# A change to a kernel

A Trainium2 kernel in raw Bass. Each change is traced through the code before it is run; then its result is given, and at the end why.

## The inputs

From the reference program:

~~~python
kernel_name = 'mk_decoder_preln_d2_seqx_r8_617a9c'
~~~

The reference program's inputs, by name, type and shape:

~~~text
x: float32 [8, 256, 128]
ctx_1024: float32 [8, 256, 128]
mask_SxS2_ik0: int32 [256, 256]
L0_attn_A_real: float32 [128]
L0_attn_A_imag: float32 [128]
L0_attn_B: float32 [128, 128]
L0_attn_C: float32 [128, 128]
L0_xattn_Wq: float32 [128, 128]
L0_xattn_bq: float32 [128]
L0_xattn_Wk: float32 [128, 128]
L0_xattn_bk: float32 [128]
L0_xattn_Wv: float32 [128, 128]
L0_xattn_bv: float32 [128]
L0_xattn_Wo: float32 [128, 128]
L0_xattn_bo: float32 [128]
L0_ffn_Wg: float32 [128, 128]
L0_ffn_bg: float32 [128]
L0_ffn_We: float32 [8, 128, 128]
L0_ffn_be: float32 [8, 128]
L1_attn_bv_q: float32 [128]
L1_attn_bv_k: float32 [128]
L1_attn_bv_v: float32 [128]
L1_xattn_Wq: float32 [128, 128]
L1_xattn_bq: float32 [128]
L1_xattn_Wk: float32 [128, 128]
L1_xattn_bk: float32 [128]
L1_xattn_Wv: float32 [128, 128]
L1_xattn_bv: float32 [128]
L1_xattn_Wo: float32 [128, 128]
L1_xattn_bo: float32 [128]
L1_ffn_Wg: float32 [8, 128]
L1_ffn_W1: float32 [8, 256, 128]
L1_ffn_W2: float32 [8, 128, 256]
L1_ffn_W3: float32 [8, 256, 128]
~~~

## The kernel

This version passes the check below. Parts that the changes do not touch are left out, as marked.

~~~python
from contextlib import ExitStack
import concourse.bass as bass
from concourse import mybir
ALU = mybir.AluOpType
ACT = mybir.ActivationFunctionType
AX = mybir.AxisListType
F32 = mybir.dt.float32
BF16 = mybir.dt.bfloat16
I32 = mybir.dt.int32
U32 = mybir.dt.uint32
P = 128
B, S, D = 8, 256, 128
NT = B * S // P
H, HD = 16, 8
E = 8
HID = 256
CAP = B * S // E
LANES = 4
ROUNDS = B // LANES
NLN = 6
SCALE = 1.0 / float(HD) ** 0.5
BIG = -1.0e30
DT = 0.01
SPLITS = 6
MROW = SPLITS * HD
KROWS = MROW + 3
NTILE = 16
NQUAD = 4
def decoder(nc, a, out):
    ctx = ExitStack()
    with ctx:
        def sb(name, shape, dt=F32):
            return ctx.enter_context(nc.sbuf_tensor(name, shape, dt))
        def sem(name):
            return ctx.enter_context(nc.semaphore(name))
        def lanes(name, shape, dt=F32):
            return [sb(f"{name}{p}", shape, dt) for p in range(LANES)]
        def bank(name):
            return ctx.enter_context(nc.psum_tensor(name, [P, 512], F32))
# ... lines 40 to 45 left out
        work_ps = lane_ps + quad_ps
        value_ps = st_ps + score_ps
        def out_ps(p):
            return lane_ps[p % 2] if p < LANES - 1 else score_ps[0]
# ... lines 50 to 61 left out
        WQ, WK, WV, WO, SB, SC = 0, 2, 4, 6, 8, 9
# ... lines 63 to 66 left out
        cols = sb("cols", [P, 12])
        CQ, CK, CAR, CAI, CSQ, CSK = 0, 2, 4, 5, 6, 7
# ... lines 69 to 82 left out
        sv = sb("sv", [P, 32])
        x_all = sb("x_all", [P, NT, D])
        z6 = sb("z6", [P, NT, D])
        nat = z6[:, 0:10, :]
        stat = lanes("stat", [P, 2, 6])
        mv = lanes("mv", [P, 2, 2])
        rstd = lanes("rstd", [P, 6])
        z = lanes("z", [P, 2, D])
        zT = lanes("zT", [P, S])
        probs_all = sb("probs_all", [P, 16, S])
        probs = [probs_all[:, 2 * i:2 * i + 2, :] for i in range(8)]
        zm = [probs_all[:, 0:E, :], probs_all[:, E:2 * E, :]]
        wa = [probs_all[:, 4 * p:4 * p + 2, :] for p in range(LANES)]
        ga = [probs_all[:, 4 * p + 2:4 * p + 4, :] for p in range(LANES)]
        ha = wa
        ytmp = lanes("ytmp", [P, S])
        parts = lanes("parts", [P, 3, S], BF16)
        rest = lanes("rest", [P, S])
# ... lines 101 to 144 left out
        U, M, F, DB = (uthr[:, i:i + 1] for i in range(4))
# ... lines 146 to 155 left out
        def dram(name, shape, dt):
            return nc.dram_tensor(name, shape, dt, kind="Internal").ap()
# ... lines 158 to 163 left out
        act_setup, dve_setup = sem("act_setup"), sem("dve_setup")
        setup_ps, setup_act, setup_dve = sem("setup_ps"), sem("setup_act"), sem("setup_dve")
        dve_chain = sem("dve_chain")
        tab_sq, tab_pow = sem("tab_sq"), sem("tab_pow")
        ctx_ld = [sem(f"ctx_ld{p}") for p in range(LANES)]
        ctxT_psum, ctxT_ready = sem("ctxT_psum"), sem("ctxT_ready")
        k_psum, k_split = sem("k_psum"), sem("k_split")
        v_psum, v_ready = sem("v_psum"), sem("v_ready")
        mv_psum, mv_ready = sem("mv_psum"), sem("mv_ready")
        k_stored = [sem(f"k_stored{p}") for p in range(LANES)]
        k_stacked = [sem(f"k_stacked{p}") for p in range(LANES)]
        ln_stats, ln_rstd, z_ready = sem("ln_stats"), sem("ln_rstd"), sem("z_ready")
        zT_psum, zT_ready = sem("zT_psum"), sem("zT_ready")
# ... lines 177 to 179 left out
        q_stored = [sem(f"q_stored{p}") for p in range(LANES)]
# ... lines 181 to 210 left out
        def nth(r, p, n=1, k=None):
            return (LANES * r + p) * n + (n if k is None else k)
        def nth_ln(r, i, p):
            return r * NLN * LANES + i * LANES + p + 1
        def nth_zp(r, i, p):
            return r * (NLN - 1) * LANES + i * LANES + p + 1
        def y_no(r, i, p):
            return (r * 5 + i) * LANES + p + 1
        def tile_no(r, l, p, u):
            return ((r * 2 + l) * LANES + p) * NTILE + u
        def wait(eng, s, v):
            if isinstance(v, int) and v <= 0:
                return
            eng.wait_ge(s, v)
        def head_at(h):
            return 64 * (h // 8), h % 8
        def xs(r, p):
            return x_all[:, bass.ds(2 * (LANES * r + p), 2), :] if not isinstance(r, int) else \
                x_all[:, 2 * (LANES * r + p):2 * (LANES * r + p) + 2, :]
        def z6s(r, p):
            t = 2 * (LANES * r + p)
            return z6[:, bass.ds(t, 2), :] if not isinstance(r, int) else z6[:, t:t + 2, :]
        def rounds(eng, body):
            body(0)
            for r in range(1, ROUNDS):
                body(r)
        turn = [([nat[:, i, :] for i in range(4 * j, 4 * j + 4)], wT[:, 4 * j:4 * j + 4, :]) for j in range(2)]
        turn.append(([nat[:, 8, :], nat[:, 9, :]], wT[:, 8:10, :]))
        for src, dst in ((w1n, w1T), (w3n, w3T)):
# ... lines 240 to 242 left out
        NSMALL = 3
        N_SMALL = 15 + 4 + 6 + 4
        POOL_SETUP = 34 + 7 * LANES
        NTURN = len(turn)
        @block.sync
        def _(sp):
# ... lines 249 to 272 left out
            K_PARTS, Q_PARTS = ((0, 0, 0), (1, 1), (2,)), ((0, 1, 2), (0, 1), (0,))
            def store_parts(p, scr, plan, s):
                slot = 0
                for run in plan:
                    n = len(run)
                    src = parts[p][:, run[0]:run[0] + 1, :].to_broadcast([P, n, S]) if run[0] == run[-1] else \
                        parts[p][:, 0:n, :]
                    sp.dma_start(scr[slot:slot + n].rearrange("s p n -> p s n"), src).then_inc(s, 16)
                    slot += n
            def load_stack(dst, scr, s):
                rows_ = scr.rearrange("s (d e t) n -> e (s d) t n", d=HD, e=2)
                for e in range(2):
                    sp.dma_start(dst[64 * e:64 * e + MROW, :, :], rows_[e]).then_inc(s, 16)
            def stack_q(r, l, p):
                sp.wait_ge(q_stored[p], 16 * 3 * (2 * r + l + 1))
                load_stack(qst[p], qscr[p], q_stacked[p])
            def body(r):
                for p in range(LANES):
                    if r > 0:
                        sp.wait_ge(y_psum, y_no(r - 1, 3, p))
                    sp.dma_start(ctx_in[p][:, :, :],
                                 a["ctx_1024"][LANES * r + p].rearrange("(t p) d -> p t d", p=P)).then_inc(ctx_ld[p], 16)
                for l in range(2):
                    for p in range(LANES):
                        sp.wait_ge(k_split, nth(r, p) + l * LANES + r * LANES)
                        store_parts(p, kscr[l][p], K_PARTS, k_stored[p])
                    for p in range(LANES):
                        sp.wait_ge(k_stored[p], 16 * 3 * (2 * r + l + 1))
                        load_stack(kst[l][p], kscr[l][p], k_stacked[p])
                for l in range(2):
                    for p in range(LANES):
                        sp.wait_ge(q_split, nth(r, p) + l * LANES + r * LANES)
                        store_parts(p, qscr[p], Q_PARTS, q_stored[p])
                        if p > 0:
                            stack_q(r, l, p - 1)
                    stack_q(r, l, LANES - 1)
                    for p in range(LANES):
                        sp.wait_ge(m_split, nth(r, p) + l * LANES + r * LANES)
                        sp.dma_start(mscr[p], mparts[p][:, :, :]).then_inc(m_stored[p], 16)
                        sp.wait_ge(m_stored[p], 16 * (2 * r + l + 1))
                        for e in range(2):
                            sp.dma_start(qst[p][64 * e + MROW:64 * e + KROWS, :, :],
                                         mscr[p][8 * e:8 * e + 8].rearrange("t j n -> j t n")).then_inc(m_stacked[p], 16)
# ... lines 316 to 323 left out
        def _(pool):
            n = [0]
            def step(ins):
                n[0] += 1
                ins.then_inc(pool_step, 1)
                pool.wait_ge(pool_step, n[0])
# ... lines 330 to 367 left out
                step(pool.memset(rstd[p][:, 4:6], -0.5))
            pool.memset(rdec[:, :], 1.0).then_inc(pool_const, 1)
            pool.wait_ge(tab_sq, 1)
            pool.tensor_tensor(sv[:, 12:13], sv[:, 10:11], sv[:, 11:12], ALU.pow).then_inc(tab_pow, 1)
            def norm(r, i, p):
                pool.wait_ge(ln_stats, nth_ln(r, i, p))
                step(pool.tensor_scalar(rstd[p][:, 0:2], mv[p][:, :, 1], 1e-5, None, ALU.add))
                pool.tensor_tensor(rstd[p][:, 2:4], rstd[p][:, 0:2], rstd[p][:, 4:6], ALU.pow).then_inc(ln_rstd, 1)
            def body(r):
                for i in range(NLN):
                    for p in range(LANES):
                        norm(r, i, p)
                    if i == 0:
                        for p in range(LANES):
                            pool.wait_ge(scan_done, nth(r, p))
                            pool.tensor_tensor(ha[p][:, 0, :], ga[p][:, 0, :], t1[:, :], ALU.mult)
                            pool.tensor_tensor(ha[p][:, 1, :], ga[p][:, 1, :], t2[:, :], ALU.mult).then_inc(h_ready, 1)
            rounds(pool, body)
            pool.wait_ge(rows_out, 32)
            for k in range(2 * E):
# ... lines 388 to 404 left out
        def _(act):
            def copy(o, i):
                return act.activation(o, i, ACT.Copy)
# ... lines 408 to 411 left out
            for i in range(0, NTURN, 2):
                act.wait_ge(setup_ps, i + 1)
                n = len(turn[i][0]) * P
                src, dst = banks[i % 6][:, 0:n].rearrange("p (k n) -> p k n", n=P), turn[i][1]
                if i == 0:
                    src = src.rearrange("p k (h d) -> p k h d", d=HD)
                    dst = dst.rearrange("p k (d h) -> p k h d", d=HD)
                copy(dst, src).then_inc(setup_act, 1)
            def zt(r, i, p):
                act.wait_ge(zT_psum, nth_zp(r, i, p))
                copy(zT[p][:, :], work_ps[p][:, 0:S]).then_inc(zT_ready, 1)
            def exps(r, l, p, v):
                n = tile_no(r, l, p, v)
                act.wait_ge(st_psum, n + 1)
                wait(act, pv_done, (n // 4 if isinstance(n, int) else quad_no(r, l, p, v // 4)) - 1)
                act.activation(probs[v % 8][:, :, :], st_ps[v % 2][:, :], ACT.Exp, scale=SCALE).then_inc(exp_done, 1)
            def quad_no(r, l, p, q):
                return ((r * 2 + l) * LANES + p) * NQUAD + q
            def evac(r, l, p, q):
                n = quad_no(r, l, p, q)
                act.wait_ge(pv_done, n + 1)
                wait(act, t_psum, n - 1)
                copy(oT[q % 2][:, :], quad_ps[q % 2][:, 0:S]).then_inc(o_evac, 1)
            def turned_out(r, l, p):
                act.wait_ge(attT_psum, r * 2 * LANES + l * LANES + p + 1)
                copy(attT[p], out_ps(p)[:, 0:S]).then_inc(attT_ready, 1)
            def body(r):
                for p in range(LANES):
                    act.wait_ge(ctxT_psum, nth(r, p))
                    copy(ctxT[p][:, :], work_ps[p][:, 0:S]).then_inc(ctxT_ready, 1)
                for l in range(2):
                    for p in range(LANES):
                        act.wait_ge(v_psum, r * 2 * LANES + l * LANES + p + 1)
                        copy(vx[l][p][:, :, :, 0:HD],
                             value_ps[p][:, 0:S].rearrange("p (t h d) -> p t h d", h=H, d=HD)).then_inc(v_ready, 1)
                for p in range(LANES):
                    act.wait_ge(mv_psum, nth(r, p))
                    copy(mvx[p][:, :, :, :], value_ps[p][:, 0:2 * H * 9]).then_inc(mv_ready, 1)
                for p in range(LANES):
                    zt(r, 0, p)
                for l in range(2):
                    if l == 1:
                        for p in range(LANES):
                            zt(r, 2, p)
                        for p in range(LANES):
                            act.wait_ge(lg_psum, nth(r, p))
                            copy(lexp[p][:, :, :], work_ps[p][:, S:2 * S]).then_inc(lg_copied, 1)
                        for p in range(LANES):
                            act.wait_ge(lg_max, nth(r, p))
                            for t in range(2):
                                ins = act.activation(th[p][:, P * t:P * t + P], lexp[p][:, t, :], ACT.Exp,
                                                     bias=lmax[p][:, 2 + t:3 + t], accum_out=lmax[p][:, 4 + t:5 + t])
                            ins.then_inc(lg_exp, 1)
                        for p in range(LANES):
                            act.wait_ge(hotT_psum, nth(r, p))
                            copy(hotT[p][:, :], work_ps[p][0:E, 0:S])
                            copy(hotTb[p][:, :], work_ps[p][0:E, 0:S]).then_inc(hotT_ready, 1)
                        for p in range(LANES):
                            act.wait_ge(zT_psum, nth_zp(r, 3, p))
                            act.activation(kb[p][:, :], work_ps[p][:, 0:S], ACT.Sign).then_inc(sign_ready, 1)
                        for p in range(LANES):
                            act.wait_ge(sg_psum, nth(r, p))
                            act.activation(th[p][:, :], work_ps[p][:, 0:384], ACT.Tanh,
                                           scale=2.0 / float(D) ** 0.5).then_inc(tanh_done, 1)
                    for p in range(LANES):
                        zt(r, 1 + 3 * l, p)
                    for p in range(LANES):
                        if l == 1:
                            act.wait_ge(m_neg, nth(r, p))
                            act.activation(emx[p][:, :, :], emx[p][:, :, :], ACT.Exp).then_inc(emx_ready, 1)
                        for q in range(NQUAD):
                            for i in range(4):
                                exps(r, l, p, 4 * q + i)
                            if q == 0 and p > 0:
                                turned_out(r, l, p - 1)
                            if q >= 1:
                                evac(r, l, p, q - 1)
                        evac(r, l, p, NQUAD - 1)
                    turned_out(r, l, LANES - 1)
            rounds(act, body)
            for j in range(4):
                act.wait_ge(zT6_psum, j + 1)
                copy(zT6[:, 4 * j:4 * j + 4, :], banks[j][:, :]).then_inc(zT6_ready, 1)
            act.wait_ge(nm_ready, 1)
            act.activation(ex[:, :], sc[:, :], ACT.Exp, bias=g[:, 2:3]).then_inc(gate_exp, 1)
            for e in range(E):
                act.wait_ge(xgT_psum, e + 1)
                copy(xgT[:, 2 * e:2 * e + 2, :], lane_ps[e % 2][:, 0:S]).then_inc(xgT_ready, 1)
                act.wait_ge(ws_psum, e + 1)
                act.activation(wslot[:, 2 * e:2 * e + 2], lane_ps[e % 2][:, S:S + 2], ACT.Exp,
                               bias=nm8[:, e:e + 1]).then_inc(wslot_ready, 1)
            for e in range(E):
                act.wait_ge(up_psum, e + 1)
# ... lines 505 to 508 left out
        def _(pe):
# ... lines 510 to 536 left out
            def quad_no(r, l, p, q):
                return ((r * 2 + l) * LANES + p) * NQUAD + q
            def zt(r, i, p):
                pe.wait_ge(z_ready, nth_ln(r, i, p))
                for t in range(2):
                    ins = tr(work_ps[p][:, P * t:P * t + P], z[p][:, t, :], ident[:, :])
                ins.then_inc(zT_psum, 1)
            def score_tile(r, l, p, u):
                n = tile_no(r, l, p, u)
                if u == 0:
                    pe.wait_ge(q_stacked[p], 16 * 2 * (2 * r + l + 1))
                    if l == 0:
                        pe.wait_ge(k_stacked[p], 16 * 4 * (r + 1))
                wait(pe, s_maxed, n - 1)
                qt, pair = u // 8, u % 8
                for i in range(2):
                    r0, t = head_at(2 * pair + i)
                    ins = mm(score_ps[u % 2][:, S * i:S * i + S], qst[p][r0:r0 + MROW, t, P * qt:P * qt + P],
                             kst[l][p][r0:r0 + MROW, t, :], start=True, stop=True)
                ins.then_inc(s_psum, 1)
            def st_tile(r, l, p, v):
                n = tile_no(r, l, p, v)
                if v == 0:
                    pe.wait_ge(m_stacked[p], 16 * 2 * (2 * r + l + 1))
                wait(pe, exp_done, n - 1)
                pair, kt = v // 2, v % 2
                if l == 1:
                    mm(st_ps[v % 2][:, :], identb[:, :], mbias[:, kt, :].unsqueeze(1).to_broadcast([P, 2, S]),
                       start=True, stop=False)
                for i in range(2):
                    r0, t = head_at(2 * pair + i)
                    ins = mm(st_ps[v % 2][:, S * i:S * i + S], kst[l][p][r0:r0 + KROWS, t, P * kt:P * kt + P],
                             qst[p][r0:r0 + KROWS, t, :], start=(l == 0), stop=(l == 0 or i == 1))
                ins.then_inc(st_psum, 1)
            def values(r, l, p, q):
                n = quad_no(r, l, p, q)
                pe.wait_ge(exp_done, 4 * n + 4)
                if p == 0 and q == 0:
                    pe.wait_ge(q_split, (2 * r + l) * LANES + LANES)
                wait(pe, norm_done, n - 1)
                for kt in range(2):
                    for j in range(4):
                        h = 4 * q + j
                        ins = mm(quad_ps[q % 2][32 * j:32 * j + 9, 0:S], vx[l][p][:, kt, h, :],
                                 probs[(4 * q + 2 * (j // 2) + kt) % 8][:, j % 2, :], start=(kt == 0), stop=(kt == 1),
                                 skip_group_check=True)
                ins.then_inc(pv_done, 1)
            def turn_out(r, l, p, q):
                n = quad_no(r, l, p, q)
                pe.wait_ge(o_evac, n + 1)
                for t in range(2):
                    ins = tr(quad_ps[q % 2][:, S + P * t:S + P * t + P], oT[q % 2][:, P * t:P * t + P], ident[:, :])
                ins.then_inc(t_psum, 1)
            def project(ps, lhs, w, brow, done):
                for t in range(2):
                    y = ps[:, S + P * t:S + P * t + P]
                    mm(y, ones[0:1, :], rows[0:1, brow, :], start=True, stop=False)
                    ins = mm(y, lhs[:, P * t:P * t + P], w, start=False, stop=True)
                ins.then_inc(done, 1)
            def body(r):
                for p in range(LANES):
                    wait(pe, z_ready, nth_ln(r - 1, NLN - 1, p) if not isinstance(r, int) or r > 0 else 0)
                    pe.wait_ge(ctx_ld[p], 16 * (r + 1))
                    for t in range(2):
                        ins = tr(work_ps[p][:, P * t:P * t + P], ctx_in[p][:, t, :], ident[:, :])
                    ins.then_inc(ctxT_psum, 1)
                for l in range(2):
                    for p in range(LANES):
                        if l == 0:
                            pe.wait_ge(ctxT_ready, nth(r, p))
                        else:
                            pe.wait_ge(k_split, r * 2 * LANES + p + 1)
                            pe.wait_ge(v_ready, r * 2 * LANES + p + 1)
                        mm(work_ps[p][:, S:2 * S], wT[:, WK + l, :], ctxT[p], start=True, stop=True).then_inc(k_psum, 1)
                        for t in range(2):
                            v = value_ps[p][:, P * t:P * t + P]
                            mm(v, ones[0:1, :], rows[0:1, l, :], start=True, stop=False)
                            ins = mm(v, ctxT[p][:, P * t:P * t + P], wT[:, WV + l, :], start=False, stop=True)
                        ins.then_inc(v_psum, 1)
                for p in range(LANES):
                    pe.wait_ge(v_ready, r * 2 * LANES + LANES + p + 1)
                    pe.wait_ge(k_split, r * 2 * LANES + LANES + p + 1)
                    for qt in range(2):
                        for kt in range(2):
                            ins = mm(value_ps[p][:, 144 * qt:144 * qt + 144].rearrange("p (h d) -> p h d", d=9),
                                     mbar[:, kt, P * qt:P * qt + P], vx[1][p][:, kt, :, 0:9], start=(kt == 0), stop=(kt == 1))
                    ins.then_inc(mv_psum, 1)
                for p in range(LANES):
                    pe.wait_ge(mv_ready, nth(r, p))
                    zt(r, 0, p)
                for p in range(LANES):
                    pe.wait_ge(zT_ready, nth_zt(r, 0, p))
                    mm(work_ps[p][:, S:2 * S], wT[:, SB, :], zT[p][:, :], start=True, stop=True).then_inc(w_psum, 1)
                for p in range(LANES):
                    pe.wait_ge(h_ready, nth(r, p))
                    for t in range(2):
                        for i in range(2):
                            ins = mm(work_ps[p][:, S + P * t:S + P * t + P], ha[p][:, i, P * t:P * t + P], wT[:, SC, :],
                                     start=(i == 0), stop=(i == 1))
                    ins.then_inc(y_psum, 1)
                for l in range(2):
                    if l == 1:
                        ffn(r)
                        sign_attention(r)
                    for p in range(LANES):
                        zt(r, 1 + 3 * l, p)
                    for p in range(LANES):
                        pe.wait_ge(zT_ready, nth_zt(r, 1 + 3 * l, p))
                        mm(work_ps[p][:, S:2 * S], wT[:, WQ + l, :], zT[p][:, :], start=True, stop=True).then_inc(q_psum, 1)
                    for u in range(NTILE):
                        score_tile(r, l, 0, u)
                    maxima(r, l, 0)
                    for p in range(LANES):
                        attend(r, l, p)
            def nth_zt(r, i, p):
                return r * (NLN - 2) * LANES + (i - (1 if i > 3 else 0)) * LANES + p + 1
            def maxima(r, l, p):
                pe.wait_ge(s_maxed, tile_no(r, l, p, NTILE - 1) + 1)
                for t in range(2):
                    ins = tr(lane_ps[p % 2][0:H, P * t:P * t + P], mx[p][:, t, :], ident[:, :])
                ins.then_inc(mT_psum, 1)
            def turn_attention(r, l, p):
                pe.wait_ge(norm_done, quad_no(r, l, p, NQUAD - 1) + 1)
                for t in range(2):
                    ins = tr(out_ps(p)[:, P * t:P * t + P], att[p][:, t, :], ident[:, :])
                ins.then_inc(attT_psum, 1)
            def project_attention(r, l, p):
                pe.wait_ge(attT_ready, r * 2 * LANES + l * LANES + p + 1)
                project(out_ps(p), attT[p], wT[:, WO + l, :], 2 + l, y_psum)
            def attend(r, l, p):
                for q in range(NQUAD):
                    for i in range(4):
                        st_tile(r, l, p, 4 * q + i)
                        if p + 1 < LANES:
                            score_tile(r, l, p + 1, 4 * q + i)
                    if q == 0 and p > 0:
                        turn_attention(r, l, p - 1)
                    if q >= 1:
                        values(r, l, p, q - 1)
                    if q == 1 and p > 0:
                        project_attention(r, l, p - 1)
                    if q >= 2:
                        turn_out(r, l, p, q - 2)
                if p + 1 < LANES:
                    maxima(r, l, p + 1)
                values(r, l, p, NQUAD - 1)
                turn_out(r, l, p, NQUAD - 2)
                turn_out(r, l, p, NQUAD - 1)
                if p == LANES - 1:
                    turn_attention(r, l, p)
                    project_attention(r, l, p)
# ... lines 688 to 710 left out
            def spread(r, p):
                pe.wait_ge(hotT_ready, nth(r, p))
                for e in range(E):
                    if p > 0 and e % 2 == 0:
                        pe.wait_ge(zm_ready, nth(r, p - 1, E // 2, e // 2 + 1))
                    ins = mm(banks[e // 2][:, S * (e % 2):S * (e % 2) + S], selb[:, e, :], hotTb[p],
                             start=True, stop=True)
                    if e % 2 == 1:
                        ins.then_inc(bc_psum, 1)
            def sign_attention(r):
                for p in range(LANES):
                    zt(r, 3, p)
                for p in range(LANES):
                    pe.wait_ge(qb_ready, nth(r, p))
                    mm(work_ps[p][:, 0:S], kb[p][:, 0:P], qb[p][:, :], start=True, stop=True)
                    mm(work_ps[p][:, S:S + P], kb[p][:, P:S], qb[p][:, P:S], start=True, stop=True).then_inc(sg_psum, 1)
                for p in range(LANES):
                    pe.wait_ge(aw_ready, nth(r, p))
                    mm(work_ps[p][:, S:S + P], aw[p][:, 0:P], z[p][:, 0, :], start=True, stop=True)
                    mm(work_ps[p][:, S + P:2 * S], aw[p][:, P:S], z[p][:, 0, :], start=True, stop=False)
                    mm(work_ps[p][:, S + P:2 * S], aw[p][:, S:384], z[p][:, 1, :], start=False, stop=True).then_inc(y_psum, 1)
# ... lines 732 to 765 left out
            def down(e):
                pe.wait_ge(hT_ready, e + 1)
                if e >= 2:
                    pe.wait_ge(y_ready, e - 1)
                for i in range(2):
                    for t in range(2):
                        ins = mm(quad_ps[e % 2][:, P * i:P * i + P], hT[e % 2][:, t, P * i:P * i + P],
                                 w2T[:, 2 * e + t, :], start=(t == 0), stop=(t == 1))
                ins.then_inc(down_psum, 1)
# ... lines 775 to 801 left out
        def _(dve):
            n = [0]
            def link(ins):
                n[0] += 1
                ins.then_inc(dve_chain, 1)
                dve.wait_ge(dve_chain, n[0])
# ... lines 808 to 872 left out
            dve.wait_ge(dve_setup, 2)
            dve.wait_ge(ld_x, 16)
            def quad_no(r, l, p, q):
                return ((r * 2 + l) * LANES + p) * NQUAD + q
            def norm_stats(r, i, p):
                x = xs(r, p)
                dve.bn_stats(stat[p][:, 0, :], x[:, 0, :])
                link(dve.bn_stats(stat[p][:, 1, :], x[:, 1, :]))
                dve.bn_aggr(mv[p][:, 0, :], stat[p][:, 0, :])
                dve.bn_aggr(mv[p][:, 1, :], stat[p][:, 1, :]).then_inc(ln_stats, 1)
            def norm_apply(r, i, p):
                x = xs(r, p)
                o = z6s(r, p) if i == NLN - 1 else z[p]
                dve.wait_ge(ln_rstd, nth_ln(r, i, p))
                for t in range(2):
                    ins = ts(o[:, t, :], x[:, t, :], mv[p][:, t, 0:1], rstd[p][:, 2 + t:3 + t], ALU.subtract, ALU.mult)
                ins.then_inc(z_ready, 1)
            def residual(r, i, p, ps):
                dve.wait_ge(y_psum, y_no(r, i, p))
                link(tt(xs(r, p), xs(r, p), ps[:, S:2 * S].rearrange("p (t d) -> p t d", t=2), ALU.add))
            def split(p, src, bias, done):
                link(ts(parts[p][:, 0, :], src, bias, None, ALU.add))
                link(stt(rest[p][:, :], src, bias, parts[p][:, 0, :], ALU.add, ALU.subtract))
                link(dve.tensor_copy(parts[p][:, 1, :], rest[p][:, :]))
                tt(parts[p][:, 2, :], rest[p][:, :], parts[p][:, 1, :], ALU.subtract).then_inc(done, 1)
            def maximum(r, l, p, u):
                k = tile_no(r, l, p, u)
                qt, pair = u // 8, u % 8
                dve.wait_ge(s_psum, k + 1)
                s2 = score_ps[u % 2][:, :].rearrange("p (i k) -> p i k", i=2)
                if l == 0:
                    dve.tensor_reduce(mx[p][:, qt, 2 * pair:2 * pair + 2], s2, AX.X, ALU.max).then_inc(s_maxed, 1)
                else:
                    for i in range(2):
                        h = 2 * pair + i
                        ins = dve.tensor_tensor_reduce(junk[p][u % 2][:, i, :], s2[:, i, :], mask[:, qt, :], 1.0, -3.0e38,
                                                       ALU.mult, ALU.max, mx[p][:, qt, h:h + 1])
                    ins.then_inc(s_maxed, 1)
            def split_max(r, l, p):
                if l == 1:
                    dve.wait_ge(s_maxed, tile_no(r, l, p, NTILE - 1) + 1)
                    ts(emx[p][:, :, :], mx[p][:, :, :], -SCALE, -1.0e-9, ALU.mult, ALU.min).then_inc(m_neg, 1)
                dve.wait_ge(mT_psum, r * 2 * LANES + l * LANES + p + 1)
                src = lane_ps[p % 2][0:H, 0:S]
                link(ts(mparts[p][:, 0, :], src, -1.0, None, ALU.mult))
                link(stt(mrest[p][:, :], src, -1.0, mparts[p][:, 0, :], ALU.mult, ALU.subtract))
                link(dve.tensor_copy(mparts[p][:, 1, :], mrest[p][:, :]))
                tt(mparts[p][:, 2, :], mrest[p][:, :], mparts[p][:, 1, :], ALU.subtract).then_inc(m_split, 1)
            def normalise(r, l, p, q):
                k = quad_no(r, l, p, q)
                dve.wait_ge(t_psum, k + 1)
                wait(dve, norm_done, k - 1)
                onum, orec = onums[q % 2], orecs[q % 2]
                t4 = quad_ps[q % 2][:, S:2 * S].rearrange("p (t j c) -> p t j c", t=2, j=4)
                num, den = t4[:, :, :, 0:HD], t4[:, :, :, HD]
                if l == 1:
                    dve.wait_ge(emx_ready, nth(r, p))
                    link(tt(onum[:, :, :, :], mvx[p][:, :, 4 * q:4 * q + 4, :],
                            emx[p][:, :, 4 * q:4 * q + 4].unsqueeze(3).to_broadcast([P, 2, 4, 9]), ALU.mult))
                    link(tt(onum[:, :, :, :], t4[:, :, :, 0:9], onum[:, :, :, :], ALU.add))
                    num, den = onum[:, :, :, 0:HD], onum[:, :, :, HD]
                link(dve.reciprocal(orec[:, :, :], den))
                tt(att[p][:, :, 32 * q:32 * q + 32].rearrange("p t (j d) -> p t j d", d=HD), num,
                   orec[:, :, :].unsqueeze(3).to_broadcast([P, 2, 4, HD]), ALU.mult).then_inc(norm_done, 1)
            def attention(r, l):
                for p in range(LANES):
                    if l == 0:
                        dve.wait_ge(k_stored[p], 16 * 3 * (2 * r + 2))
                    else:
                        dve.wait_ge(q_stored[p], 16 * 3 * (2 * r + 1))
                    dve.wait_ge(q_psum, r * 2 * LANES + l * LANES + p + 1)
                    split(p, work_ps[p][:, S:2 * S], cols[:, CQ + l:CQ + l + 1], q_split)
                for u in range(NTILE):
                    maximum(r, l, 0, u)
                split_max(r, l, 0)
                for p in range(LANES - 1):
                    if p > 0:
                        normalise(r, l, p - 1, 2)
                        normalise(r, l, p - 1, 3)
                    for q in range(NQUAD):
                        for i in range(4):
                            maximum(r, l, p + 1, 4 * q + i)
                        if q == 2 and p > 0:
                            residual(r, 1 + 3 * l, p - 1, out_ps(p - 1))
                        if q >= 2:
                            normalise(r, l, p, q - 2)
                    split_max(r, l, p + 1)
                last, ln = LANES - 1, 2 + 3 * l
                normalise(r, l, last - 1, 2)
                normalise(r, l, last - 1, 3)
                residual(r, 1 + 3 * l, last - 1, out_ps(last - 1))
                normalise(r, l, last, 0)
                norm_stats(r, ln, 0)
                norm_stats(r, ln, 1)
                normalise(r, l, last, 1)
                norm_apply(r, ln, 0)
                norm_stats(r, ln, 2)
                normalise(r, l, last, 2)
                norm_apply(r, ln, 1)
                norm_apply(r, ln, 2)
                normalise(r, l, last, 3)
                residual(r, 1 + 3 * l, last, out_ps(last))
                norm_stats(r, ln, last)
                norm_apply(r, ln, last)
            def hashed_ffn(r):
                for p in range(LANES):
                    lg = lexp[p]
                    dve.wait_ge(lg_copied, nth(r, p))
                    link(dve.tensor_reduce(lmax[p][:, 0:2], lg[:, :, :], AX.X, ALU.max))
                    ts(lmax[p][:, 2:4], lmax[p][:, 0:2], -1.0, None, ALU.mult).then_inc(lg_max, 1)
                    for t in range(2):
                        ins = stt(rest[p][:, P * t:P * t + P], lg[:, t, :], lmax[p][:, t:t + 1], iota_rev[:, :],
                                  ALU.is_ge, ALU.mult)
                    link(ins)
                    link(dve.tensor_reduce(stat[p][:, 0, 0:2], rest[p][:, :].rearrange("p (t d) -> p t d", t=2),
                                           AX.X, ALU.max))
                    for t in range(2):
                        ins = ts(ytmp[p][:, P * t:P * t + P], iota_rev[:, :], stat[p][:, 0, t:t + 1], None, ALU.is_equal)
                    link(ins)
                    dve.tensor_reduce(hot[p][:, :, :], ytmp[p][:, :].rearrange("p (t g e) -> p t e g", t=2, e=E),
                                      AX.X, ALU.max).then_inc(hot_ready, 1)
                def select(p):
                    dve.wait_ge(lg_exp, nth(r, p))
                    dve.reciprocal(lmax[p][:, 6:8], lmax[p][:, 4:6])
                    for j in range(E // 2):
                        dve.wait_ge(bc_psum, nth(r, p, E // 2, j + 1))
                        if j == 0 and p >= 2:
                            dve.wait_ge(y_psum, y_no(r, 2, p - 2))
                        tt(zm[p % 2][:, 2 * j:2 * j + 2, :], zT[p][:, :].unsqueeze(1).to_broadcast([P, 2, S]),
                           banks[j][:, :].rearrange("p (i k) -> p i k", i=2), ALU.mult).then_inc(zm_ready, 1)
                def finish(p):
                    dve.wait_ge(y_psum, y_no(r, 2, p))
                    for t in range(2):
                        ins = ts(ytmp[p][:, P * t:P * t + P], work_ps[p][:, S + P * t:S + P * t + P], 0.0,
                                 lmax[p][:, 6 + t:7 + t], ALU.max, ALU.mult)
                    link(ins)
                    link(tt(xs(r, p), xs(r, p), ytmp[p][:, :].rearrange("p (t d) -> p t d", t=2), ALU.add))
                    norm_stats(r, 3, p)
                for p in range(LANES):
                    select(p)
                    if p > 0:
                        finish(p - 1)
                finish(LANES - 1)
            def sign_attention(r):
                for p in range(LANES):
                    norm_apply(r, 3, p)
                for p in range(LANES):
                    dve.wait_ge(sign_ready, nth(r, p))
                    ts(qb[p][:, :], kb[p][:, :], sgn[:, 2:3], None, ALU.mult).then_inc(qb_ready, 1)
                for p in range(LANES):
                    dve.wait_ge(tanh_done, nth(r, p))
                    stt(aw[p][:, :], th[p][:, :], 1.0, halfmask[:, :], ALU.add, ALU.mult).then_inc(aw_ready, 1)
                for p in range(LANES):
                    dve.wait_ge(y_psum, y_no(r, 3, p))
                    link(tt(ytmp[p][:, :].rearrange("p (t d) -> p t d", t=2),
                            work_ps[p][:, S:2 * S].rearrange("p (t d) -> p t d", t=2),
                            svb[:, :].unsqueeze(1).to_broadcast([P, 2, P]), ALU.mult))
                    link(tt(xs(r, p), xs(r, p), ytmp[p][:, :].rearrange("p (t d) -> p t d", t=2), ALU.add))
                    norm_stats(r, 4, p)
                for p in range(LANES):
                    norm_apply(r, 4, p)
            def body(r):
                for p in range(LANES):
                    norm_stats(r, 0, p)
                for l in range(2):
                    for p in range(LANES):
                        dve.wait_ge(k_psum, r * 2 * LANES + l * LANES + p + 1)
                        if l == 0:
                            wait(dve, q_stored[p], 16 * 3 * 2 * r)
                        else:
                            dve.wait_ge(k_stored[p], 16 * 3 * (2 * r + 1))
                        split(p, work_ps[p][:, S:2 * S], cols[:, CK + l:CK + l + 1], k_split)
                    if l == 0:
                        for p in range(LANES):
                            norm_apply(r, 0, p)
                for p in range(LANES):
                    dve.wait_ge(w_psum, nth(r, p))
                    tt(wa[p][:, 0, :], work_ps[p][:, S:2 * S], er[:, :], ALU.mult)
                    link(tt(wa[p][:, 1, :], work_ps[p][:, S:2 * S], esin[:, :], ALU.mult))
                    for i in range(2):
                        ins = dve.tensor_tensor_scan(ga[p][:, i, :], rdec[:, :], wa[p][:, i, :], 0.0, ALU.mult, ALU.add)
                    ins.then_inc(scan_done, 1)
                for p in range(LANES):
                    residual(r, 0, p, work_ps[p])
                    norm_stats(r, 1, p)
                for p in range(LANES):
                    norm_apply(r, 1, p)
                attention(r, 0)
                hashed_ffn(r)
                sign_attention(r)
                attention(r, 1)
            rounds(dve, body)
            dve.wait_ge(gate_psum, 1)
# ... lines 1066 to 1069 left out
            ts(m8[0:1, P:2 * P].rearrange("p (c e) -> p c e", e=E), m8[0:1, 0:E].unsqueeze(1).to_broadcast([1, NT, E]),
               -1.0, None, ALU.mult).then_inc(m8_ready, 1)
            dve.wait_ge(mbc_psum, 1)
            dve.tensor_copy(nm8[:, :], t_ps[:, 136:136 + E])
            dve.tensor_copy(g[:, 2:3], t_ps[:, 128:129]).then_inc(nm_ready, 1)
            room = float(CAP) - 0.5
            def count(b, thr):
                ts(eq[:, :], sc[:, :], thr, None, ALU.is_ge, ALU.add, accum_out=cntb[:, 0:1]).then_inc(cnt_ready, 1)
                dve.wait_ge(tot_psum, 32 - b)
# ... lines 1079 to 1124 left out
            def weigh(e):
                dve.wait_ge(down_psum, e + 1)
                dve.wait_ge(wslot_ready, e + 1)
                if e >= 2:
                    dve.wait_ge(scattered[0], 16 * (e - 1))
                    dve.wait_ge(scattered[1], 16 * (e - 1))
                for i in range(2):
                    ins = ts(ysc[e % 2][:, i, :], quad_ps[e % 2][:, P * i:P * i + P],
                             wslot[:, 2 * e + i:2 * e + i + 1], rs8[:, e:e + 1], ALU.mult, ALU.mult)
                ins.then_inc(y_ready, 1)
# ... lines 1135 to 1142 left out
_INS = ["x", "ctx_1024", "mask_SxS2_ik0", "L0_attn_A_real", "L0_attn_A_imag", "L0_attn_B", "L0_attn_C",
# ... lines 1144 to 1147 left out
def kernel(**inputs):
# ... lines 1149 to 1154 left out
    for name in _INS:
        arr = _np.ascontiguousarray(inputs[name])
        arrays[f"in_{name}"] = arr
        aps[name] = nc.dram_tensor(f"in_{name}", arr.shape, _mybir.dt.from_np(arr.dtype), kind="ExternalInput").ap()
    out = nc.dram_tensor("out", (B, S, D), F32, kind="ExternalOutput").ap()
# ... lines 1160 to 1163 left out
~~~

## The check

Each version is built for the chip and then run in the instruction-level simulator with its race detector on. The run must end, and the outputs must be finite and agree with the reference within bounds. A version can fail by a data race, a semaphore race, a deadlock, NaN or inf, wrong values, a read of memory that it has not written, or a refusal by the build. The simulator fills memory that was never written with NaN and refuses most reads of bytes that still belong to an earlier tile.

## Change 1, to the kernel above

~~~diff
--- before.py
+++ after.py
@@ -86,7 +86,7 @@
         nat = z6[:, 0:10, :]
         stat = lanes("stat", [P, 2, 6])
         mv = lanes("mv", [P, 2, 2])
-        rstd = lanes("rstd", [P, 6])
+        rstd = lanes("rstd", [P, 8])
         z = lanes("z", [P, 2, D])
         zT = lanes("zT", [P, S])
         probs_all = sb("probs_all", [P, 16, S])
@@ -167,6 +167,7 @@
         tab_sq, tab_pow = sem("tab_sq"), sem("tab_pow")
         ctx_ld = [sem(f"ctx_ld{p}") for p in range(LANES)]
         ctxT_psum, ctxT_ready = sem("ctxT_psum"), sem("ctxT_ready")
+        k_raw = sem("k_raw")
         k_psum, k_split = sem("k_psum"), sem("k_split")
         v_psum, v_ready = sem("v_psum"), sem("v_ready")
         mv_psum, mv_ready = sem("mv_psum"), sem("mv_ready")
@@ -222,6 +223,7 @@
             if isinstance(v, int) and v <= 0:
                 return
             eng.wait_ge(s, v)
+        AHEAD = ((0, 6), (6, 11), (11, 16), (16, 16))
         def head_at(h):
             return 64 * (h // 8), h % 8
         def xs(r, p):
@@ -371,13 +373,29 @@
             pool.tensor_tensor(sv[:, 12:13], sv[:, 10:11], sv[:, 11:12], ALU.pow).then_inc(tab_pow, 1)
             def norm(r, i, p):
                 pool.wait_ge(ln_stats, nth_ln(r, i, p))
+                pool.tensor_scalar(rstd[p][:, 6:8], mv[p][:, :, 0], -1.0, None, ALU.mult)
                 step(pool.tensor_scalar(rstd[p][:, 0:2], mv[p][:, :, 1], 1e-5, None, ALU.add))
-                pool.tensor_tensor(rstd[p][:, 2:4], rstd[p][:, 0:2], rstd[p][:, 4:6], ALU.pow).then_inc(ln_rstd, 1)
+                ins = pool.tensor_tensor(rstd[p][:, 2:4], rstd[p][:, 0:2], rstd[p][:, 4:6], ALU.pow)
+                if i != 3:
+                    step(ins)
+                    ins = pool.tensor_tensor(rstd[p][:, 6:8], rstd[p][:, 6:8], rstd[p][:, 2:4], ALU.mult)
+                ins.then_inc(ln_rstd, 1)
+            def split(r, p):
+                pool.wait_ge(k_raw, nth(r, p))
+                if r > 0:
+                    pool.wait_ge(q_stored[p], 16 * 3 * 2 * r)
+                src = ytmp[p][:, :]
+                step(pool.tensor_copy(parts[p][:, 0, :], src))
+                step(pool.tensor_tensor(rest[p][:, :], src, parts[p][:, 0, :], ALU.subtract))
+                step(pool.tensor_copy(parts[p][:, 1, :], rest[p][:, :]))
+                pool.tensor_tensor(parts[p][:, 2, :], rest[p][:, :], parts[p][:, 1, :], ALU.subtract).then_inc(k_split, 1)
             def body(r):
                 for i in range(NLN):
                     for p in range(LANES):
                         norm(r, i, p)
                     if i == 0:
+                        for p in range(LANES):
+                            split(r, p)
                         for p in range(LANES):
                             pool.wait_ge(scan_done, nth(r, p))
                             pool.tensor_tensor(ha[p][:, 0, :], ga[p][:, 0, :], t1[:, :], ALU.mult)
@@ -417,6 +435,13 @@
                     src = src.rearrange("p k (h d) -> p k h d", d=HD)
                     dst = dst.rearrange("p k (d h) -> p k h d", d=HD)
                 copy(dst, src).then_inc(setup_act, 1)
+            def norm_apply(r, i, p):
+                o = z6s(r, p) if i == NLN - 1 else z[p]
+                act.wait_ge(ln_rstd, nth_ln(r, i, p))
+                for t in range(2):
+                    ins = act.activation(o[:, t, :], xs(r, p)[:, t, :], ACT.Identity, bias=rstd[p][:, 6 + t:7 + t],
+                                         scale=rstd[p][:, 2 + t:3 + t])
+                ins.then_inc(z_ready, 1)
             def zt(r, i, p):
                 act.wait_ge(zT_psum, nth_zp(r, i, p))
                 copy(zT[p][:, :], work_ps[p][:, 0:S]).then_inc(zT_ready, 1)
@@ -439,8 +464,14 @@
                 for p in range(LANES):
                     act.wait_ge(ctxT_psum, nth(r, p))
                     copy(ctxT[p][:, :], work_ps[p][:, 0:S]).then_inc(ctxT_ready, 1)
+                for p in range(LANES):
+                    norm_apply(r, 0, p)
                 for l in range(2):
                     for p in range(LANES):
+                        if l == 0:
+                            act.wait_ge(k_psum, 2 * r * LANES + p + 1)
+                            act.activation(ytmp[p][:, :], work_ps[p][:, S:2 * S], ACT.Identity,
+                                           bias=cols[:, CK:CK + 1]).then_inc(k_raw, 1)
                         act.wait_ge(v_psum, r * 2 * LANES + l * LANES + p + 1)
                         copy(vx[l][p][:, :, :, 0:HD],
                              value_ps[p][:, 0:S].rearrange("p (t h d) -> p t h d", h=H, d=HD)).then_inc(v_ready, 1)
@@ -474,6 +505,8 @@
                             act.activation(th[p][:, :], work_ps[p][:, 0:384], ACT.Tanh,
                                            scale=2.0 / float(D) ** 0.5).then_inc(tanh_done, 1)
                     for p in range(LANES):
+                        norm_apply(r, 1 + 3 * l, p)
+                    for p in range(LANES):
                         zt(r, 1 + 3 * l, p)
                     for p in range(LANES):
                         if l == 1:
@@ -486,8 +519,12 @@
                                 turned_out(r, l, p - 1)
                             if q >= 1:
                                 evac(r, l, p, q - 1)
+                        if p == LANES - 1:
+                            for pp in range(LANES - 1):
+                                norm_apply(r, 2 + 3 * l, pp)
                         evac(r, l, p, NQUAD - 1)
                     turned_out(r, l, LANES - 1)
+                    norm_apply(r, 2 + 3 * l, LANES - 1)
             rounds(act, body)
             for j in range(4):
                 act.wait_ge(zT6_psum, j + 1)
@@ -605,7 +642,7 @@
                         if l == 0:
                             pe.wait_ge(ctxT_ready, nth(r, p))
                         else:
-                            pe.wait_ge(k_split, r * 2 * LANES + p + 1)
+                            pe.wait_ge(k_raw, nth(r, p))
                             pe.wait_ge(v_ready, r * 2 * LANES + p + 1)
                         mm(work_ps[p][:, S:2 * S], wT[:, WK + l, :], ctxT[p], start=True, stop=True).then_inc(k_psum, 1)
                         for t in range(2):
@@ -665,10 +702,14 @@
                 project(out_ps(p), attT[p], wT[:, WO + l, :], 2 + l, y_psum)
             def attend(r, l, p):
                 for q in range(NQUAD):
+                    u, end = AHEAD[q]
                     for i in range(4):
                         st_tile(r, l, p, 4 * q + i)
-                        if p + 1 < LANES:
-                            score_tile(r, l, p + 1, 4 * q + i)
+                        while p + 1 < LANES and u < end - (3 - i) * (end - AHEAD[q][0]) // 4:
+                            score_tile(r, l, p + 1, u)
+                            u += 1
+                    if q == 2 and p + 1 < LANES:
+                        maxima(r, l, p + 1)
                     if q == 0 and p > 0:
                         turn_attention(r, l, p - 1)
                     if q >= 1:
@@ -677,8 +718,6 @@
                         project_attention(r, l, p - 1)
                     if q >= 2:
                         turn_out(r, l, p, q - 2)
-                if p + 1 < LANES:
-                    maxima(r, l, p + 1)
                 values(r, l, p, NQUAD - 1)
                 turn_out(r, l, p, NQUAD - 2)
                 turn_out(r, l, p, NQUAD - 1)
@@ -882,10 +921,9 @@
                 dve.bn_aggr(mv[p][:, 1, :], stat[p][:, 1, :]).then_inc(ln_stats, 1)
             def norm_apply(r, i, p):
                 x = xs(r, p)
-                o = z6s(r, p) if i == NLN - 1 else z[p]
                 dve.wait_ge(ln_rstd, nth_ln(r, i, p))
                 for t in range(2):
-                    ins = ts(o[:, t, :], x[:, t, :], mv[p][:, t, 0:1], rstd[p][:, 2 + t:3 + t], ALU.subtract, ALU.mult)
+                    ins = ts(z[p][:, t, :], x[:, t, :], mv[p][:, t, 0:1], rstd[p][:, 2 + t:3 + t], ALU.subtract, ALU.mult)
                 ins.then_inc(z_ready, 1)
             def residual(r, i, p, ps):
                 dve.wait_ge(y_psum, y_no(r, i, p))
@@ -950,13 +988,14 @@
                         normalise(r, l, p - 1, 2)
                         normalise(r, l, p - 1, 3)
                     for q in range(NQUAD):
-                        for i in range(4):
-                            maximum(r, l, p + 1, 4 * q + i)
                         if q == 2 and p > 0:
                             residual(r, 1 + 3 * l, p - 1, out_ps(p - 1))
+                        for u in range(*AHEAD[q]):
+                            maximum(r, l, p + 1, u)
+                        if q == 2:
+                            split_max(r, l, p + 1)
                         if q >= 2:
                             normalise(r, l, p, q - 2)
-                    split_max(r, l, p + 1)
                 last, ln = LANES - 1, 2 + 3 * l
                 normalise(r, l, last - 1, 2)
                 normalise(r, l, last - 1, 3)
@@ -965,15 +1004,11 @@
                 norm_stats(r, ln, 0)
                 norm_stats(r, ln, 1)
                 normalise(r, l, last, 1)
-                norm_apply(r, ln, 0)
                 norm_stats(r, ln, 2)
                 normalise(r, l, last, 2)
-                norm_apply(r, ln, 1)
-                norm_apply(r, ln, 2)
                 normalise(r, l, last, 3)
                 residual(r, 1 + 3 * l, last, out_ps(last))
                 norm_stats(r, ln, last)
-                norm_apply(r, ln, last)
             def hashed_ffn(r):
                 for p in range(LANES):
                     lg = lexp[p]
@@ -1029,22 +1064,13 @@
                             svb[:, :].unsqueeze(1).to_broadcast([P, 2, P]), ALU.mult))
                     link(tt(xs(r, p), xs(r, p), ytmp[p][:, :].rearrange("p (t d) -> p t d", t=2), ALU.add))
                     norm_stats(r, 4, p)
-                for p in range(LANES):
-                    norm_apply(r, 4, p)
             def body(r):
                 for p in range(LANES):
                     norm_stats(r, 0, p)
-                for l in range(2):
-                    for p in range(LANES):
-                        dve.wait_ge(k_psum, r * 2 * LANES + l * LANES + p + 1)
-                        if l == 0:
-                            wait(dve, q_stored[p], 16 * 3 * 2 * r)
-                        else:
-                            dve.wait_ge(k_stored[p], 16 * 3 * (2 * r + 1))
-                        split(p, work_ps[p][:, S:2 * S], cols[:, CK + l:CK + l + 1], k_split)
-                    if l == 0:
-                        for p in range(LANES):
-                            norm_apply(r, 0, p)
+                for p in range(LANES):
+                    dve.wait_ge(k_psum, r * 2 * LANES + LANES + p + 1)
+                    dve.wait_ge(k_stored[p], 16 * 3 * (2 * r + 1))
+                    split(p, work_ps[p][:, S:2 * S], cols[:, CK + 1:CK + 2], k_split)
                 for p in range(LANES):
                     dve.wait_ge(w_psum, nth(r, p))
                     tt(wa[p][:, 0, :], work_ps[p][:, S:2 * S], er[:, :], ALU.mult)
@@ -1055,8 +1081,6 @@
                 for p in range(LANES):
                     residual(r, 0, p, work_ps[p])
                     norm_stats(r, 1, p)
-                for p in range(LANES):
-                    norm_apply(r, 1, p)
                 attention(r, 0)
                 hashed_ffn(r)
                 sign_attention(r)
~~~

### Trace

1. The hunks in order.
- `rstd` grows to 8 columns, 32 B per lane tile. `k_raw` is a new semaphore, and `AHEAD` gives tile ranges 0–6, 6–11, 11–16 and empty.
- Pool `norm` writes `rstd[p][:, 6:8]` and, except for i = 3, multiplies it by the reciprocal root. A new Pool `split` reads `ytmp`, writes `parts` and `rest`, and increments `k_split`.
- ACT gains `norm_apply` (reads `xs` and `rstd`, writes `z` or `z6`, increments `z_ready`) and an Identity into `ytmp` that increments `k_raw`.
- PE waits on `k_raw` before the l = 1 key matmul. `attend` paces score tiles by `AHEAD` and calls `maxima` at q == 2.
- DVE keeps `norm_apply` only for i = 3, moves `residual` and `split_max`, and keeps only the l = 1 key split.

2. Are the new operands legal? Pool touches only `mv`, `rstd`, `ytmp`, `parts` and `rest`, all SBUF. ACT reads PSUM `work_ps` and takes [P, 1] bias and scale operands. The growth is 8 B per lane per partition. -mean*rstd as bias with scale rstd gives the same normalisation. Writers precede the readers: `rstd[:, 6:8]` is written at the top of `norm`. The pow result is waited for by `step(ins)` before the multiply.

3. Does the `AHEAD` pacing cover all tiles? For q = 0, the bounds at i = 0..3 are 6-18//4 = 2, 6-12//4 = 3, 6-6//4 = 5, and 6. For q = 1 they are 11-15//4 = 8, 11-10//4 = 9, 11-5//4 = 10, and 11. For q = 2 they end at 16, and q = 3 issues none. DVE consumes 0–5, 6–10 and 11–15. The tile counts match.

4. `maxima(p + 1)` at q == 2 writes columns 0:S of `lane_ps[(p+1)%2]`, the bank `residual(p-1)` reads through `out_ps(p-1)`. Could they collide? DVE now runs that residual before maxima tiles 11–15. PE waits `s_maxed >= tile_no(...,15)+1`, which closes it. The residual needs `project_attention(p-1)`, issued at q == 1, before this wait, so there is no cycle.

5. Could ACT block on `norm_apply(r, 2+3l, 0..2)` before `evac(last, 3)`? Lane 2 needs DVE `norm_stats(ln, 2)`, which follows `normalise(last, 1)`. That needs `turn_out(last, 1)`, issued by PE at q == 3, whose `o_evac` came from an earlier ACT `evac`. There is no cycle.

6. `z_ready` is now raised by ACT and DVE. DVE's i = 3 increments follow `finish(3)`, which waits for `y_psum` of i = 2 for lane 3, itself after ACT's last i = 2 apply. ACT's i = 4 applies wait for statistics that DVE takes after all its i = 3 applies. The two groups are ordered.

7. `k_split` is also raised by two engines: Pool for l = 0 and DVE for l = 1. SP waits `nth(r, p) + l * LANES + r * LANES`, which in round 0 is 1, 2, 3, 4 for l = 0 and 5, 6, 7, 8 for l = 1. The meaning of value 2 is that lane 1, l = 0 is split. Before the change one engine raised all eight in order.

8. Can DVE's first l = 1 increment precede Pool's second? DVE runs
`dve.wait_ge(k_psum, r * 2 * LANES + LANES + p + 1)`, here 5, and
`dve.wait_ge(k_stored[p], 16 * 3 * (2 * r + 1))`, here 48 on lane 0's own semaphore.
- `k_psum` = 5 needs PE's four l = 0 matmuls and the lane 0 l = 1 matmul. PE's wait is now `pe.wait_ge(k_raw, nth(r, p))`, value 1, plus `v_ready` 1. `k_raw` comes from ACT, before Pool splits anything. The old `k_split` wait went with this hunk.
- `k_stored[0]` = 48 needs three SP stores of lane 0, issued once `k_split` is 1. It says nothing of lanes 1 to 3.
- The links inside DVE `split` wait only on `dve_chain`.

9. So after Pool finishes lane 0, `k_split` is 1. From there two chains are independent. Pool runs lane 1's four steps and increments. SP stores lane 0, DVE splits lane 0 for l = 1 and increments. Either may bring the count to 2. SP's `wait_ge(k_split, 2)` followed by `store_parts(1, ...)` can then be met by DVE's increment while Pool still writes `parts[1]`. The same holds for 3 and 4: DVE lane 1 needs `k_stored[1]`, which again says nothing of Pool lanes 2 and 3.

10. Does a Pool or DVE wait elsewhere order them? Pool's `split` waits on `k_raw`, and in round 1 on `q_stored`, nothing from DVE. Within a round DVE waits directly on nothing from Pool before its l = 1 split, since `ln_rstd` waits of norm 0 moved to ACT. The suspicion stands: a wait that different increments can meet, with unordered access to `parts[1]` as its consequence.

11. The removed DVE `ln_rstd` waits also protected `mv`. At the end of round 0 DVE runs `norm_stats(0, 5, 3)`, then `norm_stats(1, 0, 0..3)`, with only `dve_chain` waits. For lanes 0–2, ACT applied norm 5 before `turned_out`, and `y_psum` carries that to DVE. For lane 3 nothing carries it: `bn_aggr` rewrites `mv[3]` while Pool's `norm(0, 5, 3)` may still read it. Pool's `norm(1, 0, 3)` likewise may rewrite `rstd[3]` against ACT's `norm_apply(0, 5, 3)`. That is a data race, met at the start of round 1.

12. `ytmp` and `rest` in round 0: Pool's `rest[p]` use precedes DVE's through `k_stored[p]`, if `k_split` means what it should. `ytmp[p]` is next written by DVE in `hashed_ffn`, much later. These add no separate fault.

13. Ranking. The `k_split` ambiguity comes in round 0's key phase, well before the `mv[3]` and `rstd[3]` races of round 1. Both follow from missing orders rather than one schedule. The forecast is a semaphore race on `k_split` first, with a data race as the alternative report.

Verdict before the run: it fails with a semaphore race (chance of passing: 4 in 100).

### Result

The version failed with a semaphore race.

~~~text
SemaphoreRace: DVE (I-7009) increments semaphore 121:k_split from 4 to 5 and is not ordered after SP (I-94)'s wait for it >= 2, which can be met by Pool (I-616) (incremented it to 2) and also by this update: on hardware the wait may pass after either.
~~~

## Trying a fix

Steps 7 to 9 already find this fault: Pool raises `k_split` to 2, and DVE's raise from 4 to 5 has no order after SP's wait for 2. DVE must wait for all four Pool splits of the round before its l = 1 splits. Step 11's `mv[3]` and `rstd[3]` gap needs a DVE wait on `z_ready` too.

~~~diff
--- before.py
+++ after.py
@@ -1067,5 +1067,7 @@
             def body(r):
                 for p in range(LANES):
+                    wait(dve, z_ready, nth_ln(r - 1, NLN - 1, p))
                     norm_stats(r, 0, p)
+                dve.wait_ge(k_split, r * 2 * LANES + LANES)
                 for p in range(LANES):
                     dve.wait_ge(k_psum, r * 2 * LANES + LANES + p + 1)
~~~

Pool owns counts 1 to 4 and DVE 5 to 8, since DVE now follows the increments that SP's waits count; `q_stored` puts Pool's round 1 after them. The `z_ready` wait is skipped in round 0 and asks for 21 to 24 in round 1, so statistics follow ACT's last applies. Pool's splits and those applies need nothing DVE does later, so no cycle appears. A buffer alias in a left-out line remains the main risk. Chance of passing: 85 in 100.

The patched version passed the check.

The run confirms that both waits together pass the check; neither was tested alone, and the patched version was not run on a chip. "DVE must wait for all four Pool splits" holds only while both engines share `k_split`; a counter per engine would also do. So the patch cures the fault with more order than the data need, and gives up DVE's lane 0 split for l = 1 beside Pool's splits of lanes 1 to 3.

## Why change 1 failed

The deciding rule is the message's, with its other half: an increment that a wait did not count is safe when it is ordered after the wait, or after the increments that the wait counted. The repair supplies the second. Before the change DVE alone made all eight increments, in order.

The values could be wrong on a chip: the Trainium skill's architecture overview says engines run in parallel and synchronise only through semaphores. SP could store `parts[1]` before Pool finishes it. That outcome was not run.

The trace in hindsight. The forecast of a semaphore race on `k_split` was right. Steps 7 to 10 decided it, and their waits and counts hold when recounted.

Step 11's second fault was not reported, and no run shows it. By the code it stands: DVE's `norm_stats(1, 0, 3)` had no order after Pool's read of `mv[3]` or ACT's `norm_apply(0, 5, 3)`. The patched version does not have it. `wait(dve, z_ready, nth_ln(r - 1, NLN - 1, p))` gives 20 + 3 + 1 = 24 there, which is ACT's lane 3, norm 5 increment. Pool's `norm(1, 0, 3)` waits for the statistics that follow, so `rstd[3]` is ordered as well.

To carry over. When part of a loop's work moves to another engine but keeps raising the same counter, check for each wait value whether the other engine's increment could supply it. List also the waits that the moved code took with it, such as those that guarded the reuse of `mv`.
